# Loading of the up-projection factors, split of the first experts, and issue order of the w2 folds on the tensor engine

A Trainium2 kernel in raw Bass, reviewed for correctness before it was run.

## The reference

~~~python
import numpy as np
import jax
import jax.numpy as jnp
def _softmax(x, axis=-1):
    return jax.nn.softmax(x, axis=axis)
def _gelu(x):
    return jax.nn.gelu(x, approximate=True)
def _silu(x):
    return jax.nn.silu(x)
def _sigmoid(x):
    return jax.nn.sigmoid(x)
def _layernorm(x, axis=-1, eps=1e-05):
    m = jnp.mean(x, axis=axis, keepdims=True)
    v = jnp.var(x, axis=axis, keepdims=True)
    return (x - m) / jnp.sqrt(v + eps)
def _scatter_add(tgt, idx, src, axis=0):
    return tgt.at[idx].add(src)
def _segment_sum(src, seg, n):
    return jax.ops.segment_sum(src, seg, n)
kernel_name = 'mk_cond_resid_d1_seqx_r8_565f58'
def setup_inputs(seed: int=0):
    np.random.seed(seed)
    _w = jnp.asarray
    def _rec_inputs():
        import jax
        import jax.numpy as jnp
        _rk = jax.random.key(seed)
        x = -0.0003929 + 0.9999 * jax.random.normal(jax.random.fold_in(_rk, 1), (32, 128, 128), jnp.float32)
        _lenS = 128 - jax.random.randint(jax.random.fold_in(_rk, 7), (32,), 0, max(1, 128 // 4) + 1, jnp.int32)
        _lenS2 = 128 - jax.random.randint(jax.random.fold_in(_rk, 8), (32,), 0, max(1, 128 // 4) + 1, jnp.int32)
        itok_B_0_7 = jax.random.randint(jax.random.fold_in(_rk, 11), (32,), 0, 8, jnp.int32)
        return (x, itok_B_0_7)
    x, itok_B_0_7 = _rec_inputs()
    def _L0_cond_setup():
        import jax, jax.numpy as jnp
        import numpy as np
        B, S, D, F = (32, 64, 128, 512)
        R_COMMON, R_DOMAIN, E = (16, 16, 8)
        ALPHA = 2.0
        def _expert_lora(x, expert_ids, Wa, Wb):
            Ab = Wa[expert_ids]
            Bb = Wb[expert_ids]
            low = jnp.einsum('bsd,brd->bsr', x, Ab)
            return ALPHA * jnp.einsum('bsr,bor->bso', low, Bb)
        key = jax.random.key(seed)
        ks = jax.random.split(key, 12)
        sd = lambda k, shape: jax.random.normal(k, shape, dtype=jnp.float32) * (1.0 / np.sqrt(shape[-1]))
        return {'hidden_states': jax.random.normal(ks[0], (B, S, D), dtype=jnp.float32), 'expert_ids': jax.random.randint(ks[1], (B,), 0, E, dtype=jnp.int32), 'wi': sd(ks[2], (F, D)), 'wo': sd(ks[3], (D, F)), 'common_wi_a': sd(ks[4], (R_COMMON, D)), 'common_wi_b': sd(ks[5], (F, R_COMMON)), 'common_wo_a': sd(ks[6], (R_COMMON, F)), 'common_wo_b': sd(ks[7], (D, R_COMMON)), 'experts_wi_a': sd(ks[8], (E, R_DOMAIN, D)), 'experts_wi_b': sd(ks[9], (F, R_DOMAIN)) * jnp.ones((E, 1, 1)) * 0.0 + sd(ks[9], (E, F, R_DOMAIN)), 'experts_wo_a': sd(ks[10], (E, R_DOMAIN, F)), 'experts_wo_b': sd(ks[11], (E, D, R_DOMAIN))}
    _L0_cond_all = _L0_cond_setup()
    _L0_cond_in = {k: v for k, v in _L0_cond_all.items() if k in ('wi', 'wo', 'common_wi_a', 'common_wi_b', 'common_wo_a', 'common_wo_b', 'experts_wi_a', 'experts_wi_b', 'experts_wo_a', 'experts_wo_b')}
    del _L0_cond_all
    return {'x': x, 'itok_B_0_7': itok_B_0_7, 'L0_cond_wi': _L0_cond_in['wi'], 'L0_cond_wo': _L0_cond_in['wo'], 'L0_cond_common_wi_a': _L0_cond_in['common_wi_a'], 'L0_cond_common_wi_b': _L0_cond_in['common_wi_b'], 'L0_cond_common_wo_a': _L0_cond_in['common_wo_a'], 'L0_cond_common_wo_b': _L0_cond_in['common_wo_b'], 'L0_cond_experts_wi_a': _L0_cond_in['experts_wi_a'], 'L0_cond_experts_wi_b': _L0_cond_in['experts_wi_b'], 'L0_cond_experts_wo_a': _L0_cond_in['experts_wo_a'], 'L0_cond_experts_wo_b': _L0_cond_in['experts_wo_b']}
def reference(x, itok_B_0_7, L0_cond_wi, L0_cond_wo, L0_cond_common_wi_a, L0_cond_common_wi_b, L0_cond_common_wo_a, L0_cond_common_wo_b, L0_cond_experts_wi_a, L0_cond_experts_wi_b, L0_cond_experts_wo_a, L0_cond_experts_wo_b):
    import jax
    import jax.numpy as jnp
    def _L0_cond_ref(hidden_states, expert_ids, wi, wo, common_wi_a, common_wi_b, common_wo_a, common_wo_b, experts_wi_a, experts_wi_b, experts_wo_a, experts_wo_b):
        import jax, jax.numpy as jnp
        import numpy as np
        B, S, D, F = (32, 64, 128, 512)
        R_COMMON, R_DOMAIN, E = (16, 16, 8)
        ALPHA = 2.0
        def _expert_lora(x, expert_ids, Wa, Wb):
            Ab = Wa[expert_ids]
            Bb = Wb[expert_ids]
            low = jnp.einsum('bsd,brd->bsr', x, Ab)
            return ALPHA * jnp.einsum('bsr,bor->bso', low, Bb)
        x = hidden_states
        hidden_i = jnp.einsum('bsd,fd->bsf', x, wi)
        hidden_i += ALPHA * jnp.einsum('bsr,fr->bsf', jnp.einsum('bsd,rd->bsr', x, common_wi_a), common_wi_b)
        hidden_i += _expert_lora(x, expert_ids, experts_wi_a, experts_wi_b)
        hidden_i = jax.nn.relu(hidden_i)
        hidden_o = jnp.einsum('bsf,df->bsd', hidden_i, wo)
        hidden_o += ALPHA * jnp.einsum('bsr,dr->bsd', jnp.einsum('bsf,rf->bsr', hidden_i, common_wo_a), common_wo_b)
        hidden_o += _expert_lora(hidden_i, expert_ids, experts_wo_a, experts_wo_b)
        return hidden_o
    x = x + _L0_cond_ref(x, itok_B_0_7, L0_cond_wi, L0_cond_wo, L0_cond_common_wi_a, L0_cond_common_wi_b, L0_cond_common_wo_a, L0_cond_common_wo_b, L0_cond_experts_wi_a, L0_cond_experts_wi_b, L0_cond_experts_wo_a, L0_cond_experts_wo_b)
    return x
_drawn_inputs = setup_inputs
def setup_inputs(seed=0):
    import zlib
    import numpy as np
    out = dict(_drawn_inputs(seed))
    spreads = {}
    factors = {}
    for name, (base, spread) in spreads.items():
        noise = np.random.default_rng([zlib.crc32(name.encode()), seed]).standard_normal(out[name].shape)
        drawn = base * np.exp(spread * noise) if base else spread * noise
        out[name] = jnp.asarray(drawn.astype(out[name].dtype))
    for name, factor in factors.items():
        out[name] = (out[name] * factor).astype(out[name].dtype)
    return out
~~~

## The kernel before

This version passed the check below.

~~~python
import concourse.bass as bass
import concourse.mybir as mybir
B, S, D, F, R, E = 32, 128, 128, 512, 16, 8
ALPHA = 2.0
CH = F // 128
HALF = E // 2
STACK = (HALF + 2) * R
UNSPLIT = 2
UP_AHEAD = 8
SLOTS = 4
OUT_PAIRS = B // 2
EPAIRS = E // 2
FOLD = 3 * 2 * R
FOLDS = 2 * CH
WARM_UP = 7
def build(nc, x_t, x, ids, wi_t, up_factors, co, eo_a, eo_b, wo_t, out):
    F32, F32R, I32 = mybir.dt.float32, mybir.dt.float32r, mybir.dt.int32
    ALU, ACT = mybir.AluOpType, mybir.ActivationFunctionType
    from contextlib import ExitStack
    ctx = ExitStack()
    with ctx:
        def sb(name, shape, dt):
            return ctx.enter_context(nc.sbuf_tensor(name, shape, dt))
        def bank(name):
            return ctx.enter_context(nc.psum_tensor(name, [128, 512], F32))
        def sem(name):
            return ctx.enter_context(nc.semaphore(name))
        ids_sb = sb("ids_sb", [1, B], I32)
        xt_sb = sb("xt_sb", [128, B, S], F32)
        x_sb = sb("x_sb", [128, B, D], F32)
        wi_sb = sb("wi_sb", [128, F], F32)
        up_b = sb("up_b", [STACK, 2, F], F32)
        up_a = sb("up_a", [STACK, 2, HALF, D], F32)
        up_b_hi = sb("up_b_hi", [STACK, 2, F], F32R)
        up_b_lo = sb("up_b_lo", [STACK, 2, F], F32R)
        up_a_hi = sb("up_a_hi", [STACK, 2, HALF, D], F32R)
        up_a_lo = sb("up_a_lo", [STACK, 2, HALF, D], F32R)
        co_sb = sb("co_sb", [R, F + D], F32)
        eo_a_sb = sb("eo_a_sb", [FOLD, EPAIRS, F], F32)
        eo_b_sb = sb("eo_b_sb", [FOLD, EPAIRS, 2, D], F32)
        wo_sb = sb("wo_sb", [128, CH, D], F32)
        w1 = sb("w1", [128, E, F], F32)
        w2 = sb("w2", [128, E, CH, D], F32)
        wo_common = sb("wo_common", [128, CH, D], F32)
        fold_a = sb("fold_a", [FOLD, EPAIRS, F], F32R)
        fold_b = sb("fold_b", [FOLD, EPAIRS, 2, D], F32R)
        row_w1 = sb("row_w1", [128, SLOTS, F], F32)
        zeros = sb("zeros", [128, 512], F32R)
        hidden = sb("hidden", [128, UP_AHEAD, CH, S], F32)
        out_sb = sb("out_sb", [128, 2, 2, D], F32)
        up_ps = [bank(f"up_ps{k}") for k in range(SLOTS)]
        down_ps = [bank(f"down_ps{p}") for p in range(2)]
        w2_ps = [bank(f"w2_ps{k}") for k in range(2)] + [down_ps[1]]
        ids_in, wi_in, co_in, wo_in = sem("ids_in"), sem("wi_in"), sem("co_in"), sem("wo_in")
        up_b_in = [sem(f"up_b_in{h}") for h in range(2)]
        up_a_in = [sem(f"up_a_in{h}") for h in range(2)]
        eo_a_in, eo_b_in = sem("eo_a_in"), sem("eo_b_in")
        xt_first_in, xt_rest_in, x_in = sem("xt_first_in"), sem("xt_rest_in"), sem("x_in")
        w1_product = sem("w1_product")
        wo_product = sem("wo_product")
        w2_product = sem("w2_product")
        up_product = sem("up_product")
        down_product = sem("down_product")
        fold_a_rounded, fold_b_rounded = sem("fold_a_rounded"), sem("fold_b_rounded")
        first_w1_made = sem("first_w1_made")
        hidden_made = sem("hidden_made")
        up_hi_made, up_lo_made = sem("up_hi_made"), sem("up_lo_made")
        w1_made = sem("w1_made")
        wo_common_made = sem("wo_common_made")
        w2_made = sem("w2_made")
        row_w1_made = sem("row_w1_made")
        out_made = sem("out_made")
        zeroed, fold_a_made, fold_b_made = sem("zeroed"), sem("fold_a_made"), sem("fold_b_made")
        stored = [sem(f"stored{p}") for p in range(2)]
        block = ctx.enter_context(nc.Block())
        @block.sync
        def _(sp):
            for h in range(2):
                sp.dma_start(up_b[:, h, :], up_factors[h, :, 0:F]).then_inc(up_b_in[h], 16)
            sp.dma_start(wi_sb[:, :], wi_t).then_inc(wi_in, 16)
            sp.dma_start(eo_b_sb[:, :, :, :].rearrange("p a e d -> p (a e d)"),
                         bass.AP(eo_b.tensor, 0, [[0, 3], [EPAIRS * 2 * D, 2 * R], [1, EPAIRS * 2 * D]]))\
                .then_inc(eo_b_in, 16)
            sp.dma_start(eo_a_sb[:, :, :].rearrange("p a f -> p (a f)"),
                         bass.AP(eo_a.tensor, 0, [[0, 3], [EPAIRS * F, 2 * R], [1, EPAIRS * F]]))\
                .then_inc(eo_a_in, 16)
            sp.dma_start(xt_sb[:, 0:UP_AHEAD, :], x_t[:, 0:UP_AHEAD, :]).then_inc(xt_first_in, 16)
            sp.dma_start(wo_sb[:, :, :], wo_t).then_inc(wo_in, 16)
            sp.dma_start(xt_sb[:, UP_AHEAD:B, :], x_t[:, UP_AHEAD:B, :]).then_inc(xt_rest_in, 16)
            sp.dma_start(x_sb[:, :, :], x).then_inc(x_in, 16)
            def store(n, p):
                sp.wait_ge(out_made, n + 1)
                sp.dma_start(out[:, bass.ds(n, 1), :, :].rearrange("t n r d -> t (n r) d"),
                             out_sb[:, p, :, :]).then_inc(stored[p], 16)
            with sp.Fori(0, OUT_PAIRS // 2 - 1) as i:
                for p in range(2):
                    store(i * 2 + p, p)
            store(OUT_PAIRS - 2, 0)
            for r in range(2):
                sp.wait_ge(out_made, OUT_PAIRS + r)
                sp.dma_start(out[:, OUT_PAIRS - 1, r, :], out_sb[:, 1, r, :]).then_inc(stored[1], 16)
            for p in range(2):
                sp.wait_ge(stored[p], 16 * (OUT_PAIRS // 2 + p))
        @block.gpsimd
        def _(pool):
            pool.memset(zeros[:, :].bitcast(F32), 0.0).then_inc(zeroed, 1)
            low = slice(2 * 2 * R, 3 * 2 * R)
            pool.wait_ge(zeroed, 1)
            pool.wait_ge(fold_b_rounded, 1)
            pool.tensor_tensor(fold_b[low, :, :, :].rearrange("p a e d -> p (a e d)"),
                               eo_b_sb[low, :, :, :].rearrange("p a e d -> p (a e d)"),
                               fold_b[low, :, :, :].rearrange("p a e d -> p (a e d)"), ALU.subtract)\
                .then_inc(fold_b_made, 1)
            low = slice(2 * R, 2 * 2 * R)
            pool.wait_ge(fold_b_made, 1)
            for c in range(CH):
                cols = slice(c * 128, (c + 1) * 128)
                pool.wait_ge(fold_a_rounded, c // 2 + 1)
                pool.tensor_tensor(fold_a[low, :, cols], eo_a_sb[low, :, cols], fold_a[low, :, cols], ALU.subtract)\
                    .then_inc(fold_a_made, 1)
        @block.scalar
        def _(act):
            act.dma_start(up_a[:, 0, :, :].rearrange("p e d -> p (e d)"), up_factors[0, :, F:F + HALF * D])\
                .then_inc(up_a_in[0], 16)
            act.dma_start(up_a[:, 1, :, :].rearrange("p e d -> p (e d)"), up_factors[1, :, F:F + HALF * D])\
                .then_inc(up_a_in[1], 16)
            act.dma_start(ids_sb[:, :], ids).then_inc(ids_in, 16)
            act.dma_start(co_sb[:, :], co).then_inc(co_in, 16)
            def expert(j):
                return act.value_load(ids_sb[0:1, j:j + 1], min_val=0, max_val=E - 1)
            act.wait_ge(eo_b_in, 16)
            act.activation(fold_b[:, :, :, :].rearrange("p a e d -> p (a e d)"),
                           eo_b_sb[:, :, :, :].rearrange("p a e d -> p (a e d)"), ACT.Copy).then_inc(fold_b_rounded, 1)
            act.wait_ge(ids_in, 16)
            experts = [expert(j) for j in range(SLOTS)]
            act.wait_ge(eo_a_in, 16)
            for h in range(2):
                cols = slice(h * F // 2, (h + 1) * F // 2)
                act.activation(fold_a[:, :, cols], eo_a_sb[:, :, cols], ACT.Copy).then_inc(fold_a_rounded, 1)
            def copy_w1(j, e):
                act.wait_ge(w1_made, e + 1)
                if j >= SLOTS:
                    act.wait_ge(up_product, j - SLOTS + 1)
                act.activation(row_w1[:, j % SLOTS, :], w1[:, bass.ds(e, 1), :].rearrange("p e f -> p (e f)"),
                               ACT.Copy).then_inc(first_w1_made, 1)
            def relu(j, k):
                act.wait_ge(up_product, j + 1)
                act.activation(hidden[:, k, :, :].rearrange("p c t -> p (c t)"), up_ps[k % SLOTS][:, :],
                               ACT.Relu).then_inc(hidden_made, 1)
            for j in range(SLOTS):
                copy_w1(j, experts[j])
            experts += [expert(j) for j in range(SLOTS, UP_AHEAD)]
            for j in range(UP_AHEAD):
                relu(j, j)
                if j + SLOTS < UP_AHEAD:
                    copy_w1(j + SLOTS, experts[j + SLOTS])
            with act.Fori(1, B // UP_AHEAD) as i:
                for k in range(UP_AHEAD):
                    relu(i * UP_AHEAD + k, k)
        @block.vector
        def _(dve):
            def finish(n, p, reused=True):
                if reused:
                    dve.wait_ge(stored[p], (n - p) * 8)
                else:
                    dve.wait_ge(x_in, 16)
                dve.wait_ge(down_product, n * 2 + 2)
                dve.tensor_tensor(out_sb[:, p, :, :], down_ps[p][:, 0:2 * D].rearrange("p (r d) -> p r d", r=2),
                                  x_sb[:, bass.ds(n * 2, 2), :], ALU.add).then_inc(out_made, 1)
            def copy_w1(j, k):
                e = dve.value_load(ids_sb[0:1, bass.ds(j, 1)], min_val=0, max_val=E - 1)
                dve.wait_ge(up_product, j - SLOTS + 1)
                dve.tensor_copy(row_w1[:, k, :], w1[:, bass.ds(e, 1), :].rearrange("p e f -> p (e f)"))\
                    .then_inc(row_w1_made, 1)
            for h in range(2):
                to_split = slice(UNSPLIT if h == 0 else 0, HALF)
                parts = ((up_b_in[h], up_b[:, h, :], up_b_hi[:, h, :], up_b_lo[:, h, :]),
                         (up_a_in[h], up_a[:, h, to_split, :], up_a_hi[:, h, to_split, :], up_a_lo[:, h, to_split, :]))
                for loaded, whole, high, low in parts:
                    dve.wait_ge(loaded, 16)
                    dve.tensor_copy(high, whole).then_inc(up_hi_made, 1)
                for k, (loaded, whole, high, low) in enumerate(parts):
                    dve.wait_ge(up_hi_made, h * 2 + k + 1)
                    dve.tensor_tensor(low, whole, high, ALU.subtract).then_inc(up_lo_made, 1)
            dve.wait_ge(wi_in, 16)
            for e in range(E):
                dve.wait_ge(w1_product, e + 1)
                dve.scalar_tensor_tensor(out=w1[:, e, :], in0=up_ps[e % SLOTS][:, :], scalar=ALPHA, in1=wi_sb[:, :],
                                         op0=ALU.mult, op1=ALU.add).then_inc(w1_made, 1)
            dve.wait_ge(wo_in, 16)
            dve.wait_ge(wo_product, 1)
            dve.scalar_tensor_tensor(out=wo_common[:, :, :].rearrange("p c d -> p (c d)"), in0=down_ps[0][:, :],
                                     scalar=ALPHA, in1=wo_sb[:, :, :].rearrange("p c d -> p (c d)"),
                                     op0=ALU.mult, op1=ALU.add).then_inc(wo_common_made, 1)
            dve.wait_ge(wo_common_made, 1)
            for n in range(FOLDS):
                c, e = n // 2, n % 2 * 4
                dve.wait_ge(w2_product, n + 1)
                dve.scalar_tensor_tensor(
                    out=w2[:, e:e + 4, c, :], in0=w2_ps[n % 3][:, :].rearrange("p (e d) -> p e d", e=4), scalar=ALPHA,
                    in1=wo_common[:, c, :].rearrange("p (o d) -> p o d", o=1).to_broadcast([128, 4, D]),
                    op0=ALU.mult, op1=ALU.add).then_inc(w2_made, 1)
            for k in range(SLOTS):
                copy_w1(UP_AHEAD + k, k)
            for n in range(2):
                finish(n, n, reused=False)
            with dve.Fori(UP_AHEAD // SLOTS + 1, B // SLOTS) as i:
                for k in range(SLOTS):
                    if k % 2 == 0:
                        finish(i * 2 + (k // 2 - 4), k // 2)
                    copy_w1(i * SLOTS + k, k)
            for n in range(OUT_PAIRS - 4, OUT_PAIRS - 1):
                finish(n, n % 2)
            dve.wait_ge(stored[1], (OUT_PAIRS - 2) * 8)
            for r, bank_of_row in ((0, down_ps[1]), (1, w2_ps[0])):
                dve.wait_ge(down_product, B - 1 + r)
                dve.tensor_tensor(out_sb[:, 1, r, :], bank_of_row[:, 0:D], x_sb[:, B - 2 + r, :], ALU.add)\
                    .then_inc(out_made, 1)
        @block.tensor
        def _(pe):
            def expert(j):
                return pe.value_load(ids_sb[0:1, bass.ds(j, 1)], min_val=0, max_val=E - 1)
            def up(j, k, first=False):
                if first:
                    pe.wait_ge(first_w1_made, j + 1)
                else:
                    pe.wait_ge(row_w1_made, j - UP_AHEAD + 1)
                if first and j < SLOTS:
                    pe.wait_ge(w1_made, E - SLOTS + j + 1)
                else:
                    pe.wait_ge(hidden_made, j - SLOTS + 1)
                for c in range(CH):
                    last = pe.matmul(up_ps[k][:, c * S:(c + 1) * S],
                                     row_w1[:, k, c * 128:(c + 1) * 128],
                                     xt_sb[:, bass.ds(j, 1), :].rearrange("p j t -> p (j t)"), start=True, stop=True)
                last.then_inc(up_product, 1)
            def down(j, k, e, out_read=None, into=None):
                if into is None:
                    into = down_ps[k // 2 % 2][:, k % 2 * D:(k % 2 + 1) * D]
                if out_read is not None:
                    pe.wait_ge(out_made, out_read)
                pe.wait_ge(hidden_made, j + 1)
                for c in range(CH):
                    last = pe.matmul(into, hidden[:, k, c, :],
                                     w2[:, bass.ds(e, 1), c, :].rearrange("p e d -> p (e d)"),
                                     start=(c == 0), stop=(c == CH - 1))
                last.then_inc(down_product, 1)
            def fold_w2(n):
                if n == 0:
                    pe.wait_ge(fold_b_made, 1)
                if n % 2 == 0:
                    pe.wait_ge(fold_a_made, n // 2 + 1)
                if n >= 3:
                    pe.wait_ge(w2_made, n - 2)
                for k in range(2):
                    c, pair = n // 2, n % 2 * 2 + k
                    last = pe.matmul(w2_ps[n % 3][:, k * 2 * D:(k + 1) * 2 * D], fold_a[:, pair, c * 128:(c + 1) * 128],
                                     fold_b[:, pair, :, :].rearrange("p e d -> p (e d)"), start=True, stop=True)
                last.then_inc(w2_product, 1)
            pe.wait_ge(zeroed, 1)
            for n in range(WARM_UP):
                pe.matmul(down_ps[0][:, :], zeros[:, 0:128], zeros[:, :], start=True, stop=True)
            for e in range(E):
                h = e // HALF
                if e == 0:
                    pe.wait_ge(up_b_in[0], 16)
                    pe.wait_ge(up_a_in[0], 16)
                if e >= SLOTS:
                    pe.wait_ge(w1_made, e - SLOTS + 1)
                if e < UNSPLIT:
                    last = pe.matmul(up_ps[e % SLOTS][:, :], up_a[:, h, e % HALF, :], up_b[:, h, :],
                                     start=True, stop=True)
                else:
                    if e == UNSPLIT or e == HALF:
                        pe.wait_ge(up_lo_made, h * 2 + 2)
                    for n, (a, b) in enumerate(((up_a_hi, up_b_hi), (up_a_lo, up_b_hi), (up_a_hi, up_b_lo))):
                        last = pe.matmul(up_ps[e % SLOTS][:, :], a[:, h, e % HALF, :], b[:, h, :],
                                         start=(n == 0), stop=(n == 2))
                last.then_inc(w1_product, 1)
            pe.wait_ge(co_in, 16)
            for c in range(CH):
                last = pe.matmul(down_ps[0][:, c * D:(c + 1) * D], co_sb[:, c * 128:(c + 1) * 128],
                                 co_sb[:, F:F + D], start=True, stop=True)
            last.then_inc(wo_product, 1)
            for n in range(3):
                fold_w2(n)
            pe.wait_ge(ids_in, 16)
            pe.wait_ge(xt_first_in, 16)
            experts = []
            for j in range(UP_AHEAD):
                up(j, j % SLOTS, first=True)
                experts.append(expert(j))
                if j + 3 < FOLDS:
                    fold_w2(j + 3)
            pe.wait_ge(w2_made, FOLDS)
            pe.wait_ge(wo_common_made, 1)
            for j in range(UP_AHEAD - 1):
                down(j, j, experts[j], out_read=(j // 2 - 1 if j >= 4 and j % 2 == 0 else None))
            pe.wait_ge(xt_rest_in, 16)
            with pe.Fori(1, B // UP_AHEAD) as i:
                for k in range(UP_AHEAD):
                    j = i * UP_AHEAD + k
                    up(j, k % SLOTS)
                    down(j - 1, (k - 1) % UP_AHEAD, expert(j - 1),
                         out_read=(i * (UP_AHEAD // 2) + (k // 2 - 1) if k % 2 == 1 else None))
            down(B - 1, UP_AHEAD - 1, expert(B - 1), into=w2_ps[0][:, 0:D])
def kernel(x, itok_B_0_7, L0_cond_wi, L0_cond_wo, L0_cond_common_wi_a, L0_cond_common_wi_b,
           L0_cond_common_wo_a, L0_cond_common_wo_b, L0_cond_experts_wi_a, L0_cond_experts_wi_b,
           L0_cond_experts_wo_a, L0_cond_experts_wo_b):
    import numpy as np
    import concourse.bacc as bacc
    from concourse.bass_utils import run_bass_kernel_spmd
    def lay(a):
        return np.ascontiguousarray(a)
    x = np.asarray(x)
    ei_a = np.asarray(L0_cond_experts_wi_a)
    up_factors = np.zeros((2, STACK, F + HALF * D), np.float32)
    for h in range(2):
        up_factors[h, :HALF * R, :F] = np.asarray(L0_cond_experts_wi_b)[h * HALF:(h + 1) * HALF]\
            .transpose(0, 2, 1).reshape(HALF * R, F)
        up_factors[h, HALF * R:(HALF + 1) * R, :F] = np.asarray(L0_cond_common_wi_b).T
        for k in range(HALF):
            cols = slice(F + k * D, F + (k + 1) * D)
            up_factors[h, k * R:(k + 1) * R, cols] = ei_a[h * HALF + k]
            up_factors[h, HALF * R:(HALF + 1) * R, cols] = np.asarray(L0_cond_common_wi_a)
    eo_a = np.asarray(L0_cond_experts_wo_a).reshape(EPAIRS, 2, R, F).transpose(1, 2, 0, 3)
    by_pair = np.asarray(L0_cond_experts_wo_b).reshape(EPAIRS, 2, D, R)
    eo_b = np.zeros((2, R, EPAIRS, 2, D), np.float32)
    for k in range(2):
        eo_b[k, :, :, k, :] = by_pair[:, k].transpose(2, 0, 1)
    arrays = {
        "x_t": lay(x.transpose(2, 0, 1)),
        "x": lay(x.transpose(1, 0, 2)),
        "ids": lay(np.asarray(itok_B_0_7).reshape(1, B)),
        "wi_t": lay(np.asarray(L0_cond_wi).T),
        "up_factors": up_factors,
        "co": lay(np.concatenate([np.asarray(L0_cond_common_wo_a), np.asarray(L0_cond_common_wo_b).T], 1)),
        "eo_a": lay(eo_a.reshape(2 * R, EPAIRS, F)),
        "eo_b": eo_b.reshape(2 * R, EPAIRS, 2, D),
        "wo_t": lay(np.asarray(L0_cond_wo).T.reshape(CH, 128, D).transpose(1, 0, 2)),
    }
    nc = bacc.Bacc("TRN2", target_bir_lowering=False, num_devices=1)
    args = [nc.dram_tensor(n, a.shape, mybir.dt.from_np(a.dtype), kind="ExternalInput").ap()
            for n, a in arrays.items()]
    args.append(nc.dram_tensor("out", (S, OUT_PAIRS, 2, D), mybir.dt.float32, kind="ExternalOutput").ap())
    build(nc, *args)
    result = run_bass_kernel_spmd(nc, [arrays], core_ids=[0])
    return lay(result.results[0]["out"].reshape(S, B, D).transpose(1, 0, 2))
~~~

## The change

The change aims to start the tensor engine's real work sooner. The up factors move into one tile, `up_sb`, so that a single SP transfer brings the first half's b factors together with expert 0's a factor, and the first product needs only that transfer. Only expert 0 stays a plain fp32 product; expert 1 joins the three-term float32r split, and one warm-up matmul is dropped. Two w2 folds instead of three precede the first row's up product, and the remaining six are interleaved one per row.

~~~diff
--- before.py
+++ after.py
@@ -4,16 +4,16 @@
 ALPHA = 2.0
 CH = F // 128
 HALF = E // 2
 STACK = (HALF + 2) * R
-UNSPLIT = 2
+UNSPLIT = 1
 UP_AHEAD = 8
 SLOTS = 4
 OUT_PAIRS = B // 2
 EPAIRS = E // 2
 FOLD = 3 * 2 * R
 FOLDS = 2 * CH
-WARM_UP = 7
+WARM_UP = 6
 def build(nc, x_t, x, ids, wi_t, up_factors, co, eo_a, eo_b, wo_t, out):
     F32, F32R, I32 = mybir.dt.float32, mybir.dt.float32r, mybir.dt.int32
     ALU, ACT = mybir.AluOpType, mybir.ActivationFunctionType
     from contextlib import ExitStack
@@ -28,10 +28,9 @@
         ids_sb = sb("ids_sb", [1, B], I32)
         xt_sb = sb("xt_sb", [128, B, S], F32)
         x_sb = sb("x_sb", [128, B, D], F32)
         wi_sb = sb("wi_sb", [128, F], F32)
-        up_b = sb("up_b", [STACK, 2, F], F32)
-        up_a = sb("up_a", [STACK, 2, HALF, D], F32)
+        up_sb = sb("up_sb", [STACK, 2, F + HALF * D], F32)
         up_b_hi = sb("up_b_hi", [STACK, 2, F], F32R)
         up_b_lo = sb("up_b_lo", [STACK, 2, F], F32R)
         up_a_hi = sb("up_a_hi", [STACK, 2, HALF, D], F32R)
         up_a_lo = sb("up_a_lo", [STACK, 2, HALF, D], F32R)
@@ -71,13 +70,16 @@
         row_w1_made = sem("row_w1_made")
         out_made = sem("out_made")
         zeroed, fold_a_made, fold_b_made = sem("zeroed"), sem("fold_a_made"), sem("fold_b_made")
         stored = [sem(f"stored{p}") for p in range(2)]
+        up_b = up_sb[:, :, 0:F]
+        up_a = up_sb[:, :, F:F + HALF * D].rearrange("p h (e d) -> p h e d", e=HALF)
         block = ctx.enter_context(nc.Block())
         @block.sync
         def _(sp):
-            for h in range(2):
-                sp.dma_start(up_b[:, h, :], up_factors[h, :, 0:F]).then_inc(up_b_in[h], 16)
+            first_cols = F + UNSPLIT * D
+            sp.dma_start(up_sb[:, 0, 0:first_cols], up_factors[0, :, 0:first_cols]).then_inc(up_b_in[0], 16)
+            sp.dma_start(up_sb[:, 1, 0:F], up_factors[1, :, 0:F]).then_inc(up_b_in[1], 16)
             sp.dma_start(wi_sb[:, :], wi_t).then_inc(wi_in, 16)
             sp.dma_start(eo_b_sb[:, :, :, :].rearrange("p a e d -> p (a e d)"),
                          bass.AP(eo_b.tensor, 0, [[0, 3], [EPAIRS * 2 * D, 2 * R], [1, EPAIRS * 2 * D]]))\
                 .then_inc(eo_b_in, 16)
@@ -119,12 +121,11 @@
                 pool.tensor_tensor(fold_a[low, :, cols], eo_a_sb[low, :, cols], fold_a[low, :, cols], ALU.subtract)\
                     .then_inc(fold_a_made, 1)
         @block.scalar
         def _(act):
-            act.dma_start(up_a[:, 0, :, :].rearrange("p e d -> p (e d)"), up_factors[0, :, F:F + HALF * D])\
-                .then_inc(up_a_in[0], 16)
-            act.dma_start(up_a[:, 1, :, :].rearrange("p e d -> p (e d)"), up_factors[1, :, F:F + HALF * D])\
-                .then_inc(up_a_in[1], 16)
+            first_cols = F + UNSPLIT * D
+            act.dma_start(up_sb[:, 0, first_cols:], up_factors[0, :, first_cols:]).then_inc(up_a_in[0], 16)
+            act.dma_start(up_sb[:, 1, F:], up_factors[1, :, F:]).then_inc(up_a_in[1], 16)
             act.dma_start(ids_sb[:, :], ids).then_inc(ids_in, 16)
             act.dma_start(co_sb[:, :], co).then_inc(co_in, 16)
             def expert(j):
                 return act.value_load(ids_sb[0:1, j:j + 1], min_val=0, max_val=E - 1)
@@ -263,9 +264,8 @@
             for e in range(E):
                 h = e // HALF
                 if e == 0:
                     pe.wait_ge(up_b_in[0], 16)
-                    pe.wait_ge(up_a_in[0], 16)
                 if e >= SLOTS:
                     pe.wait_ge(w1_made, e - SLOTS + 1)
                 if e < UNSPLIT:
                     last = pe.matmul(up_ps[e % SLOTS][:, :], up_a[:, h, e % HALF, :], up_b[:, h, :],
@@ -281,18 +281,18 @@
             for c in range(CH):
                 last = pe.matmul(down_ps[0][:, c * D:(c + 1) * D], co_sb[:, c * 128:(c + 1) * 128],
                                  co_sb[:, F:F + D], start=True, stop=True)
             last.then_inc(wo_product, 1)
-            for n in range(3):
+            for n in range(2):
                 fold_w2(n)
             pe.wait_ge(ids_in, 16)
             pe.wait_ge(xt_first_in, 16)
             experts = []
             for j in range(UP_AHEAD):
                 up(j, j % SLOTS, first=True)
                 experts.append(expert(j))
-                if j + 3 < FOLDS:
-                    fold_w2(j + 3)
+                if j + 2 < FOLDS:
+                    fold_w2(j + 2)
             pe.wait_ge(w2_made, FOLDS)
             pe.wait_ge(wo_common_made, 1)
             for j in range(UP_AHEAD - 1):
                 down(j, j, experts[j], out_read=(j // 2 - 1 if j >= 4 and j % 2 == 0 else None))
~~~

## The check

The check is the build for the chip, then a run in the instruction-level simulator with its race detector on. The run must end, and the outputs must be finite and agree with the reference within bounds. The ways it can end:

A. it passes
B. a data race: two accesses to the same memory (SBUF, PSUM or DRAM) that nothing orders, a PSUM bank conflict among them
C. a semaphore race: a wait that different increments can meet, or an increment or clear that is not ordered with a wait and can change what the wait sees
D. deadlock or hang: instructions wait on each other for ever, whether the build finds the cycle, the simulator stops, or the run times out
E. NaN or inf turns up in an output or on the way
F. wrong values: finite, but they differ from the reference by more than the check allows
G. a read of memory that was never written or still holds another tile's data, or an access out of bounds
H. the build refuses the kernel: no space, an operand or instruction that the hardware rules do not allow, or a check of the builder such as low-precision accumulation
I. the chip stops the program with an error

## The review, before the run

**Loads into `up_sb`.** A row holds 2 × 1024 floats. Four transfers write it:
- SP writes half 0, columns 0:640 (`up_b_in[0]`), since `first_cols` = 512 + 128.
- SP writes half 1, columns 0:512 (`up_b_in[1]`).
- ACT writes half 0, columns 640:1024 (`up_a_in[0]`).
- ACT writes half 1, columns 512:1024 (`up_a_in[1]`).

They are disjoint and cover all 2048 columns on 96 partitions. The zero rows 80–95 come from `np.zeros`. Each semaphore has one DMA of 16, so `>= 16` is unambiguous.

**The dropped wait on `up_a_in[0]` (most suspect).** Expert 0 reads `up_a[:, 0, 0, :]`, which is columns 512:640, and `up_b[:, 0, :]`, which is 0:512. Both lie in the transfer behind `pe.wait_ge(up_b_in[0], 16)`. PE reads no other raw a factor, because `e < UNSPLIT` holds only for e = 0. DVE's a part for half 0 is `to_split = slice(1, 4)`, columns 640:1024, exactly ACT's transfer, and DVE still waits on `up_a_in[0]`.

**Split operands.** For e = 1, `e == UNSPLIT` triggers the wait `up_lo_made >= 2`. DVE makes both lows only after waiting `up_hi_made` 1 and 2, so all four operands are ready. For e = 4 the wait is 4. `up_a_hi[:, 0, 0, :]` and its low are never written and never read.

**Views.** `up_sb[:, :, F:F + HALF * D].rearrange("p h (e d) -> p h e d", e=HALF)` only splits a unit-stride dimension. Dim 0 still steps one row. The [96, 3, 128] shapes of the copy and subtract agree. SBUF use stays at 8 KiB for the raw factors.

**Fold order.** Folds 0 and 1 come first; `j + 2 < FOLDS` gives folds 2 to 7 at j = 0 to 5. All eight are issued once and in order, so DVE's `w2_product` waits 1 to 8 still name the same folds.

**Banks of the folds.** Fold n ≥ 3 reuses `w2_ps[n % 3]` after `w2_made >= n - 2`, which is the evacuation of fold n − 3. The third bank is `down_ps[1]`, written by folds 2 and 5. Downs start after `w2_made >= 8`. `down_ps[0]` runs from warm-up to common product in PE order, and downs wait for `wo_common_made`.

**Deadlock.** up(0) to up(3) need `first_w1_made` 1 to 4 and `w1_made` 5 to 8, none of which needs a fold. up(4) to up(7) need ACT's relu and copy, which need `w1_made` and earlier `up_product` values only. DVE's fold 7 needs PE to have passed up(5), and up(5) needs nothing from DVE past the w1 products. DVE's `copy_w1` for rows 8 to 11 waits for `up_product` 5 to 8, after the folds. The downs' `out_made` waits of 1 and 2 follow from `finish(0)` and `finish(1)`. There is no cycle.

**Index loads on DVE.** DVE never waits on `ids_in` and runs `value_load` before its `up_product` wait. It has already waited for `w2_product >= 8`, and PE issues fold 7 after `pe.wait_ge(ids_in, 16)`. Fold 2 also moved behind that wait, so the chain is intact.

**Row weights.** DVE overwrites `row_w1[:, k]` after `up_product >= 5 + k`, the product of row 4 + k that reads ACT's copy. This is unchanged.

**Fold operands.** Even folds still wait for `fold_a_made >= n // 2 + 1`; fold 0 waits for `fold_b_made`. Pool's increments imply ACT's rounding of those columns.

**PSUM accumulation.** Each three-term group owns a whole `up_ps` bank and starts at n = 0. Fold and row products use one start and stop per column range and accumulate nothing across them.

**Numerics.** Expert 1 moves to the hi·hi + lo·hi + hi·lo form already used by experts 2 to 7. The warm-up count has no effect on values.

The place of least trust is the dropped `up_a_in[0]` wait with the column boundary at 640; the arithmetic closes it.

A 94%, B 2%, C 0.5%, D 1%, E 0.3%, F 0.7%, G 0.5%, H 0.9%, I 0.1%.
Forecast: A.

## The result

The version passed the check.

## Which parts matter

Each of these was run through the same check:

- the change without its part at lines 8 to 8 (from `UNSPLIT = 2`) of the kernel before: passed the check
- the change without its part at lines 78 to 126 (from `for h in range(2):`) of the kernel before: failed with a data race ("RaceCondition: Single-core race (core 0) / READ(up_sb) without proper synchronization with prior op WRITE(up_sb) that updates up_a_in0 to 16, but this READ only waited on up_a_in0 >= 0. The prior op is SDMA packets on HWDGE queue of Activation (qActDynamicHW) engines 0,1,2,3,4,5,6,7,8,9,10,11,12,13,14,15 (#0 on engine 0). / Prior Instruction I-111 : ACT DMACopy out=[dt.float32@up_sb_set+512:[[2048, 96], [1, 512]]] in=[dt.float32@up_factors_set+512:[[1024, 96], [1, 512]]] queue=qActDynamicHW mode=Copy oob_is_err=True cce_op=AluOpType.bypass single_packet=")
- the change without its part at lines 267 to 267 (from `pe.wait_ge(up_a_in[0], 16)`) of the kernel before: passed the check

## Why

The change holds because the wait it drops had become redundant, and the runs with parts left out show which part made it so.

**The load boundary and the dropped wait.** With `UNSPLIT = 1`, `first_cols = F + UNSPLIT * D` is 512 + 128 = 640. SP loads half 0's columns 0:640 under `up_b_in[0]`, and ACT loads 640:1024 under `up_a_in[0]`. PE's fp32 product for expert 0 reads columns 0:512 through `up_b` and 512:640 through `up_a`. Both lie in SP's transfer, so `pe.wait_ge(up_b_in[0], 16)` covers them. One DMA feeds that semaphore, and the skill page "DMA: Bandwidth & Descriptors" says the full 16 means that all its data has landed.

The runs bear this out from both sides. With the removed `pe.wait_ge(up_a_in[0], 16)` put back, the check still passes, so the wait is harmless; the change passes without it under the race detector, so no race it guarded against was found.

With the old loads kept, the check fails with a race. ACT then writes `up_sb_set+512:[[2048, 96], [1, 512]]`, which is columns 512:1024 and includes expert 0's factor. The tool says the reader "only waited on up_a_in0 >= 0". The printed text does not name the reader. By the code it is PE's expert 0 product, since DVE still waits on `up_a_in[h]` before its copy.

**Boundary and split move together.** The same constant sets the transfer boundary, the branch `if e < UNSPLIT` and DVE's `to_split`. With `UNSPLIT = 2` kept, SP carries columns 0:768, PE reads experts 0 and 1 from there, and DVE splits `slice(2, HALF)` from ACT's 768:1024. That run passed. A boundary fixed at `F` alone would give ACT the columns of the run that raced. A boundary fixed at 640 with `UNSPLIT = 2` would expose expert 1 in the same way (not run).

**Expert 1 in the split form.** `e == UNSPLIT` now fires at e = 1 and waits for `up_lo_made` 2. DVE makes the second low only after both highs, and `slice(1, 4)` includes expert 1. The passing run shows the three-term product stays within bounds.

**Fold order.** Folds 0 and 1 come first, and `j + 2 < FOLDS` issues 2 to 7 at j = 0 to 5. That makes eight increments of `w2_product`, in the order of DVE's loop. Changing only the count to `range(2)` and leaving `j + 3` would skip fold 2. DVE's third evacuation would then meet fold 3's increment and read a bank that fold 3 did not write (not run).

Fold n ≥ 3 waits for `w2_made >= n - 2`, the evacuation of fold n − 3, so no bank is refilled early. The latest such wait is fold 7's, for 5. The fifth evacuation needs fold 4, which PE issues at j = 2, ahead of fold 7 at j = 5. There is no cycle.

**DVE's index loads.** DVE never waits on `ids_in`. Its `value_load` for row 8 follows `w2_product` 8, and PE issues fold 7 after `pe.wait_ge(ids_in, 16)`.

The evidence does not test the fold order or the count of warm-up products separately. Every run of the changed code has both, the racing one included, so the account of those two parts rests on the code.

## On a chip

The simulator pass does not show whether the earlier start and the six warm-up products gain time on a chip: the skill page "TensorE: Matmul & The Clock Gate" says the PE clock rises only after a busy window of about 3.4 µs that runs free of the kernel's start. How closely a chip's float32r products match the simulator's for expert 1 rests on nothing shown.

## The review in hindsight

The forecast of A was right. The step that decided it was the column count behind "The dropped wait on `up_a_in[0]`": expert 0 reads 512:640 and 0:512, both inside SP's transfer of 0:640. The runs agree with it: the change passes under the race detector without the wait, and the old loads without the wait race against ACT's write of columns 512:1024.

One sentence of the deadlock paragraph is wrong as written: "up(5) needs nothing from DVE past the w1 products." In code order PE issues fold 6 at j = 4, before up(5), and fold 6 waits for `w2_made >= 4`, which DVE raises. So PE reaches up(5) only after DVE's fourth evacuation. The conclusion stands, because that evacuation needs no fold later than fold 3, issued at j = 1. The proof should have followed the fold waits inside PE's stream as well as the waits inside `up`.

## What to carry to other kernels

When a change drops a wait because a transfer was regrouped, write down the columns of each transfer with its semaphore, then the columns of each read, and check that every transfer a read touches has a semaphore that still orders it before that read. The regrouping and the removal are one change: here the removal without the regrouping was a data race. Deriving the transfer boundary and the reader's branch from one constant kept them in step, and both values tried passed.
